# Splitting the routing step on ScalarE: router-query copies and GELU become two pipeline steps with separate semaphores

A Trainium2 kernel in raw Bass, reviewed for correctness before it was run.

## The reference

~~~python
import numpy as np
import jax
import jax.numpy as jnp
def _softmax(x, axis=-1):
    return jax.nn.softmax(x, axis=axis)
def _gelu(x):
    return jax.nn.gelu(x, approximate=True)
def _silu(x):
    return jax.nn.silu(x)
def _sigmoid(x):
    return jax.nn.sigmoid(x)
def _layernorm(x, axis=-1, eps=1e-05):
    m = jnp.mean(x, axis=axis, keepdims=True)
    v = jnp.var(x, axis=axis, keepdims=True)
    return (x - m) / jnp.sqrt(v + eps)
def _scatter_add(tgt, idx, src, axis=0):
    return tgt.at[idx].add(src)
def _segment_sum(src, seg, n):
    return jax.ops.segment_sum(src, seg, n)
kernel_name = 'mk_decoder_preln_d1_seqx_r2_4d025f'
def setup_inputs(seed: int=0):
    np.random.seed(seed)
    _w = jnp.asarray
    def _rec_inputs():
        import jax
        import jax.numpy as jnp
        _rk = jax.random.key(seed)
        x = 0.0002417 + 0.9998 * jax.random.normal(jax.random.fold_in(_rk, 1), (32, 224, 512), jnp.float32)
        _lenS = 224 - jax.random.randint(jax.random.fold_in(_rk, 7), (32,), 0, max(1, 224 // 4) + 1, jnp.int32)
        _lenS2 = 750 - jax.random.randint(jax.random.fold_in(_rk, 8), (32,), 0, max(1, 750 // 4) + 1, jnp.int32)
        _ctx_1024P = jax.random.normal(jax.random.fold_in(_rk, 11), (32, 16, 512), jnp.float32)
        _ctx_1024c = jax.random.dirichlet(jax.random.fold_in(_rk, 511), 0.3 * jnp.ones((16,), jnp.float32), (32, 750))
        _ctx_1024t = jnp.einsum('bsk,bkd->bsd', _ctx_1024c, _ctx_1024P)
        _ctx_1024t = _ctx_1024t * jax.lax.rsqrt(jnp.mean(jnp.square(_ctx_1024t)) + 1e-12) * 0.953939
        ctx_1024 = 7.22013e-05 + 1.00017 * (_ctx_1024t + 0.3 * jax.random.normal(jax.random.fold_in(_rk, 611), (32, 750, 512), jnp.float32))
        return (x, ctx_1024)
    x, ctx_1024 = _rec_inputs()
    def _L0_attn_setup():
        import jax, jax.numpy as jnp
        import numpy as np
        NUM_HEADS = 16
        key = jax.random.key(seed)
        ks = jax.random.split(key, 6)
        B, S, D = (2, 1024, 512)
        x = jax.random.normal(ks[0], (B, S, D), dtype=jnp.float32)
        s = 1.0 / np.sqrt(D)
        Wq = jax.random.normal(ks[1], (D, D), dtype=jnp.float32) * s
        Wk = jax.random.normal(ks[2], (D, D), dtype=jnp.float32) * s
        Wv = jax.random.normal(ks[3], (D, D), dtype=jnp.float32) * s
        Wff = jax.random.normal(ks[4], (D, D), dtype=jnp.float32) * s
        bff = jax.random.normal(ks[5], (D,), dtype=jnp.float32) * 0.01
        return {'x': x, 'Wq': Wq, 'Wk': Wk, 'Wv': Wv, 'Wff': Wff, 'bff': bff}
    _L0_attn_all = _L0_attn_setup()
    _L0_attn_in = {k: v for k, v in _L0_attn_all.items() if k in ('Wq', 'Wk', 'Wv', 'Wff', 'bff')}
    del _L0_attn_all
    def _L0_xattn_setup():
        import jax, jax.numpy as jnp
        import numpy as np
        D_MODEL = 512
        B, S = (4, 1024)
        key = jax.random.key(seed)
        ks = jax.random.split(key, 10)
        s = 1.0 / np.sqrt(D_MODEL)
        return {'k': jax.random.normal(ks[0], (B, S, D_MODEL), jnp.float32), 'v': jax.random.normal(ks[1], (B, S, D_MODEL), jnp.float32), 'q': jax.random.normal(ks[2], (B, S, D_MODEL), jnp.float32), 'Wk': jax.random.normal(ks[3], (D_MODEL, D_MODEL), jnp.float32) * s, 'Wv': jax.random.normal(ks[4], (D_MODEL, D_MODEL), jnp.float32) * s, 'bv': jnp.zeros((D_MODEL,), jnp.float32), 'Wq': jax.random.normal(ks[5], (D_MODEL, D_MODEL), jnp.float32) * s, 'bq': jnp.zeros((D_MODEL,), jnp.float32), 'Wo': jax.random.normal(ks[6], (D_MODEL, D_MODEL), jnp.float32) * s, 'bo': jnp.zeros((D_MODEL,), jnp.float32)}
    _L0_xattn_all = _L0_xattn_setup()
    _L0_xattn_in = {k: v for k, v in _L0_xattn_all.items() if k in ('Wk', 'Wv', 'bv', 'Wq', 'bq', 'Wo', 'bo')}
    del _L0_xattn_all
    def _L0_ffn_setup():
        import math
        import jax, jax.numpy as jnp
        import numpy as np
        B, S, H, BOT, RD, N, K = (4, 1024, 512, 128, 48, 2048, 8)
        key = jax.random.key(seed)
        ks = jax.random.split(key, 12)
        hidden_states = jax.random.normal(ks[0], (B, S, H), jnp.float32)
        q_proj_w = jax.random.normal(ks[1], (BOT, H), jnp.float32) * (1.0 / math.sqrt(H))
        router_w = jax.random.normal(ks[2], (RD, BOT), jnp.float32) * (1.0 / math.sqrt(BOT))
        aux_keys = jax.random.normal(ks[3], (N, BOT), jnp.float32) * 0.01
        aux_values = jax.random.normal(ks[4], (N, H), jnp.float32) * 0.02
        reliability_mask = jax.random.uniform(ks[5], (N,), jnp.float32)
        unc_w1 = jax.random.normal(ks[6], (H // 4, H), jnp.float32) * (1.0 / math.sqrt(H))
        unc_b1 = jnp.zeros((H // 4,), jnp.float32)
        unc_w2 = jax.random.normal(ks[7], (1, H // 4), jnp.float32) * 0.02
        unc_b2 = jnp.zeros((1,), jnp.float32)
        gate_w1 = jnp.asarray(0.5, jnp.float32)
        gate_bias = jnp.asarray(-1.0, jnp.float32)
        return {'hidden_states': hidden_states, 'q_proj_w': q_proj_w, 'router_w': router_w, 'aux_keys': aux_keys, 'aux_values': aux_values, 'reliability_mask': reliability_mask, 'unc_w1': unc_w1, 'unc_b1': unc_b1, 'unc_w2': unc_w2, 'unc_b2': unc_b2, 'gate_w1': gate_w1, 'gate_bias': gate_bias}
    _L0_ffn_all = _L0_ffn_setup()
    _L0_ffn_in = {k: v for k, v in _L0_ffn_all.items() if k in ('q_proj_w', 'router_w', 'aux_keys', 'aux_values', 'reliability_mask', 'unc_w1', 'unc_b1', 'unc_w2', 'unc_b2', 'gate_w1', 'gate_bias')}
    del _L0_ffn_all
    return {'x': x, 'ctx_1024': ctx_1024, 'L0_attn_Wq': _L0_attn_in['Wq'], 'L0_attn_Wk': _L0_attn_in['Wk'], 'L0_attn_Wv': _L0_attn_in['Wv'], 'L0_attn_Wff': _L0_attn_in['Wff'], 'L0_attn_bff': _L0_attn_in['bff'], 'L0_xattn_Wk': _L0_xattn_in['Wk'], 'L0_xattn_Wv': _L0_xattn_in['Wv'], 'L0_xattn_bv': _L0_xattn_in['bv'], 'L0_xattn_Wq': _L0_xattn_in['Wq'], 'L0_xattn_bq': _L0_xattn_in['bq'], 'L0_xattn_Wo': _L0_xattn_in['Wo'], 'L0_xattn_bo': _L0_xattn_in['bo'], 'L0_ffn_q_proj_w': _L0_ffn_in['q_proj_w'], 'L0_ffn_router_w': _L0_ffn_in['router_w'], 'L0_ffn_aux_keys': _L0_ffn_in['aux_keys'], 'L0_ffn_aux_values': _L0_ffn_in['aux_values'], 'L0_ffn_reliability_mask': _L0_ffn_in['reliability_mask'], 'L0_ffn_unc_w1': _L0_ffn_in['unc_w1'], 'L0_ffn_unc_b1': _L0_ffn_in['unc_b1'], 'L0_ffn_unc_w2': _L0_ffn_in['unc_w2'], 'L0_ffn_unc_b2': _L0_ffn_in['unc_b2'], 'L0_ffn_gate_w1': _L0_ffn_in['gate_w1'], 'L0_ffn_gate_bias': _L0_ffn_in['gate_bias']}
def reference(x, ctx_1024, L0_attn_Wq, L0_attn_Wk, L0_attn_Wv, L0_attn_Wff, L0_attn_bff, L0_xattn_Wk, L0_xattn_Wv, L0_xattn_bv, L0_xattn_Wq, L0_xattn_bq, L0_xattn_Wo, L0_xattn_bo, L0_ffn_q_proj_w, L0_ffn_router_w, L0_ffn_aux_keys, L0_ffn_aux_values, L0_ffn_reliability_mask, L0_ffn_unc_w1, L0_ffn_unc_b1, L0_ffn_unc_w2, L0_ffn_unc_b2, L0_ffn_gate_w1, L0_ffn_gate_bias):
    import jax
    import jax.numpy as jnp
    def _L0_attn_ref(x, Wq, Wk, Wv, Wff, bff):
        import jax, jax.numpy as jnp
        import numpy as np
        NUM_HEADS = 16
        B, S, D = x.shape
        H = NUM_HEADS
        Dh = D // H
        q = x @ Wq.T * (1.0 / jnp.sqrt(jnp.asarray(D, x.dtype)))
        k = x @ Wk.T
        v = x @ Wv.T
        q = q.reshape(B, S, H, Dh)
        k = k.reshape(B, S, H, Dh)
        v = v.reshape(B, S, H, Dh)
        scores = jnp.einsum('bqhd,bkhd->bhqk', q, k)
        attn = jax.nn.softmax(scores, axis=-1)
        out = jnp.einsum('bhqk,bkhd->bqhd', attn, v).reshape(B, S, D)
        return out @ Wff.T + bff
    def _L0_xattn_ref(k, v, q, Wk, Wv, bv, Wq, bq, Wo, bo):
        import jax, jax.numpy as jnp
        import numpy as np
        D_MODEL = 512
        B, S = (4, 1024)
        kp = jnp.einsum('bsd,ed->bse', k, Wk)
        vp = jnp.einsum('bsd,ed->bse', v, Wv) + bv
        qp = jnp.einsum('bsd,ed->bse', q, Wq) + bq
        scale = 1.0 / jnp.sqrt(jnp.float32(kp.shape[-1]))
        scores = jnp.einsum('bqd,bkd->bqk', qp, kp) * scale
        probs = jax.nn.softmax(scores, axis=-1)
        ctx = jnp.einsum('bqk,bkd->bqd', probs, vp)
        return jnp.einsum('bqd,ed->bqe', ctx, Wo) + bo
    def _L0_ffn_ref(hidden_states, q_proj_w, router_w, aux_keys, aux_values, reliability_mask, unc_w1, unc_b1, unc_w2, unc_b2, gate_w1, gate_bias):
        import math
        import jax, jax.numpy as jnp
        import numpy as np
        B, S, H, BOT, RD, N, K = (4, 1024, 512, 128, 48, 2048, 8)
        query = jnp.einsum('bsh,dh->bsd', hidden_states, q_proj_w)
        rq = jnp.einsum('bsd,rd->bsr', query, router_w)
        rk = jnp.einsum('nd,rd->nr', aux_keys, router_w)
        scores = jnp.einsum('bsr,nr->bsn', rq, rk) / math.sqrt(RD)
        scores = scores + reliability_mask[None, None, :]
        top_scores, top_idx = jax.lax.top_k(scores, K)
        mean = hidden_states.mean(axis=-1, keepdims=True)
        variance = ((hidden_states - mean) ** 2).mean(axis=-1)
        log_var = jnp.log1p(variance)
        normalized_var = log_var / (log_var.mean() + 1e-06)
        h1 = jax.nn.gelu(jnp.einsum('bsh,fh->bsf', hidden_states, unc_w1) + unc_b1, approximate=False)
        learned = (jnp.einsum('bsf,of->bso', h1, unc_w2) + unc_b2)[..., 0]
        uncertainty = jnp.clip(normalized_var * 0.5 + jax.nn.sigmoid(learned) * 2.5, 0.0, 5.0)
        gate = jax.nn.sigmoid(gate_w1 * uncertainty + gate_bias)
        w = jax.nn.softmax(top_scores, axis=-1)
        v = aux_values[top_idx]
        agg = jnp.einsum('bsk,bskh->bsh', w, v)
        out = hidden_states + gate[..., None] * agg
        return out
    x = x + _L0_attn_ref(_layernorm(x, axis=-1), L0_attn_Wq, L0_attn_Wk, L0_attn_Wv, L0_attn_Wff, L0_attn_bff)
    x = x + _L0_xattn_ref(ctx_1024, ctx_1024, _layernorm(x, axis=-1), L0_xattn_Wk, L0_xattn_Wv, L0_xattn_bv, L0_xattn_Wq, L0_xattn_bq, L0_xattn_Wo, L0_xattn_bo)
    x = x + _L0_ffn_ref(_layernorm(x, axis=-1), L0_ffn_q_proj_w, L0_ffn_router_w, L0_ffn_aux_keys, L0_ffn_aux_values, L0_ffn_reliability_mask, L0_ffn_unc_w1, L0_ffn_unc_b1, L0_ffn_unc_w2, L0_ffn_unc_b2, L0_ffn_gate_w1, L0_ffn_gate_bias)
    return x
_drawn_inputs = setup_inputs
def setup_inputs(seed=0):
    import zlib
    import numpy as np
    out = dict(_drawn_inputs(seed))
    spreads = {'L0_xattn_bv': (0.0, 0.1),
     'L0_xattn_bq': (0.0, 0.45),
     'L0_xattn_bo': (0.0, 0.1),
     'L0_ffn_unc_b1': (0.0, 0.8)}
    factors = {'L0_attn_Wq': 3.088,
     'L0_attn_Wk': 3.016,
     'L0_attn_bff': 6.089,
     'L0_ffn_q_proj_w': 8.0,
     'L0_ffn_router_w': 8.0,
     'L0_ffn_aux_keys': 8.0,
     'L0_ffn_aux_values': 8.0,
     'L0_ffn_unc_w1': 8.0,
     'L0_ffn_unc_w2': 8.0}
    for name, (base, spread) in spreads.items():
        noise = np.random.default_rng([zlib.crc32(name.encode()), seed]).standard_normal(out[name].shape)
        drawn = base * np.exp(spread * noise) if base else spread * noise
        out[name] = jnp.asarray(drawn.astype(out[name].dtype))
    for name, factor in factors.items():
        out[name] = (out[name] * factor).astype(out[name].dtype)
    return out
~~~

## The kernel before

This version passed the check below.

Parts that the change does not touch are left out, as marked.

~~~python
from contextlib import ExitStack
import concourse.bass as bass
from concourse import mybir
F32 = mybir.dt.float32
F32R = mybir.dt.float32r
U32 = mybir.dt.uint32
ALL = slice(None)
ALU = mybir.AluOpType
ACT = mybir.ActivationFunctionType
AX_X = mybir.AxisListType.X
AX_XY = mybir.AxisListType.XY
P = 128
B, S, D = 32, 224, 512
C = D // P
T, R = 2, S // 2
H = 16
DH = D // H
HB = P // DH
NB = H // HB
SK = 750
KC = 6
KP = SK // KC
HK = SK // 2
N, K8, RD = 2048, 8, 48
BOT = 128
LO = 64
RS = LO + RD
RK = RS + 1
KG = 2
SLOTS = 2
PARTS = K8 // KG
CHUNKS = T * PARTS
BANK = 512
EPS = 1e-5
BANKS = {"A": 4, "X": 2, "F": 2}
ORDER = (
    ("A", "score", 0), ("N", "stat", 0), ("A", "share", 0), ("X", "enter", 0), ("X", "enter", 1), ("A", "qk", 2),
    ("G", "gather", 1), ("N", "root", 0), ("X", "stat", 0), ("X", "root", 0), ("X", "norm", 0), ("A", "value", 0),
    ("N", "spread", 0), ("X", "turn", 0), ("F", "stat", 0), ("G", "sum", 2), ("A", "prob", 0), ("F", "root", 0),
    ("F", "norm", 0), ("X", "query", 0), ("G", "sum", 3), ("A", "score", 1), ("G", "gather", 2), ("F", "turn", 0),
    ("A", "share", 1), ("X", "score", 0), ("A", "qk", 3), ("G", "sum", 4), ("X", "score", 1), ("N", "center", 0),
    ("F", "route", 0), ("X", "prob", 0), ("A", "mix", 0), ("A", "prob", 1), ("F", "learn", 0), ("F", "score", 0),
    ("G", "sum", 5), ("A", "mix", 1), ("X", "prob", 1), ("F", "score", 1), ("A", "score", 2), ("F", "top", 0),
    ("G", "gather", 3), ("A", "share", 2), ("X", "mix", 0), ("X", "mix", 1), ("G", "sum", 6), ("A", "prob", 2),
    ("F", "score", 2), ("A", "score", 3), ("G", "sum", 7), ("X", "out", 0), ("F", "score", 3), ("A", "share", 3),
    ("X", "out", 1), ("A", "mix", 2), ("A", "prob", 3), ("F", "top", 1), ("F", "gather", 0), ("Q", "qk", 0),
    ("R", "load", 0), ("F", "sum", 0), ("Q", "qk", 1), ("A", "mix", 3), ("R", "bias", 0), ("F", "sum", 1),
)
LAST = (
    ("G", "gather", 1, 29), ("Z", "load", 14, 31), ("X", "enter", 0, 31), ("X", "enter", 1, 31),
    ("Z", "load", 11, 31), ("X", "stat", 0, 31), ("X", "root", 0, 31), ("X", "norm", 0, 31), ("X", "turn", 0, 31),
    ("Z", "load", 16, 31), ("Z", "load", 10, 31), ("X", "query", 0, 31), ("F", "stat", 0, 30), ("F", "root", 0, 30),
    ("F", "norm", 0, 30), ("G", "sum", 2, 29), ("F", "turn", 0, 30), ("G", "sum", 3, 29), ("G", "gather", 2, 29),
    ("Z", "load", 17, 31), ("X", "score", 0, 31), ("Z", "load", 6, 31), ("F", "route", 0, 30), ("Z", "load", 2, 31),
    ("Z", "load", 3, 31), ("Z", "load", 0, 31), ("G", "sum", 4, 29), ("X", "score", 1, 31), ("F", "learn", 0, 30),
    ("Z", "load", 9, 31), ("G", "sum", 5, 29), ("G", "gather", 3, 29), ("F", "score", 0, 30), ("Z", "load", 4, 31),
    ("X", "prob", 0, 31), ("F", "score", 1, 30), ("X", "prob", 1, 31), ("G", "sum", 6, 29), ("Z", "load", 7, 31),
    ("F", "top", 0, 30), ("F", "score", 2, 30), ("X", "mix", 0, 31), ("G", "sum", 7, 29), ("F", "gather", 0, 30),
    ("Z", "load", 8, 31), ("Z", "load", 1, 31), ("X", "mix", 1, 31), ("Z", "load", 18, 31), ("F", "score", 3, 30),
    ("Z", "load", 12, 31), ("F", "top", 1, 30), ("Z", "load", 15, 31), ("G", "sum", 0, 30), ("X", "out", 0, 31),
    ("X", "out", 1, 31), ("G", "sum", 1, 30), ("G", "gather", 1, 30), ("F", "stat", 0, 31), ("F", "root", 0, 31),
    ("F", "norm", 0, 31), ("Z", "load", 5, 31), ("Z", "log", 0, 31), ("Z", "gate", 0, 31), ("Z", "load", 13, 31),
    ("G", "sum", 2, 30), ("Z", "scale", 0, 31), ("Z", "scale", 1, 31), ("G", "sum", 3, 30), ("G", "gather", 2, 30),
    ("Z", "scale", 2, 31), ("F", "turn", 0, 31), ("F", "route", 0, 31), ("G", "sum", 4, 30), ("Z", "load", 25, 31),
    ("Z", "scale", 3, 31), ("Z", "scale", 4, 31), ("Z", "scale", 5, 31), ("F", "learn", 0, 31), ("G", "sum", 5, 30),
    ("G", "gather", 3, 30), ("Z", "scale", 6, 31), ("Z", "gate", 1, 31), ("F", "score", 0, 31), ("F", "score", 1, 31),
    ("F", "top", 0, 31), ("Z", "load", 28, 31), ("Z", "scale", 7, 31), ("Z", "load", 19, 31), ("Z", "scale", 8, 31),
    ("Z", "load", 27, 31), ("G", "sum", 6, 30), ("Z", "load", 21, 31), ("Z", "load", 23, 31), ("F", "score", 2, 31),
    ("Z", "scale", 9, 31), ("Z", "load", 22, 31), ("Z", "scale", 10, 31), ("G", "sum", 7, 30), ("F", "gather", 0, 31),
    ("F", "score", 3, 31), ("F", "top", 1, 31), ("Z", "scale", 11, 31), ("Z", "load", 20, 31), ("Z", "scale", 12, 31),
    ("Z", "scale", 13, 31), ("Z", "scale", 14, 31), ("G", "sum", 0, 31), ("G", "sum", 1, 31), ("G", "gather", 1, 31),
    ("Z", "scale", 15, 31), ("G", "sum", 2, 31), ("Z", "scale", 16, 31), ("G", "sum", 3, 31), ("G", "gather", 2, 31),
    ("G", "sum", 4, 31), ("Z", "scale", 17, 31), ("Z", "scale", 18, 31), ("Z", "scale", 19, 31), ("G", "sum", 5, 31),
    ("G", "gather", 3, 31), ("Z", "scale", 20, 31), ("Z", "load", 24, 31), ("Z", "scale", 21, 31),
    ("Z", "scale", 22, 31), ("Z", "scale", 23, 31), ("Z", "scale", 24, 31), ("G", "sum", 6, 31),
    ("Z", "load", 26, 31), ("Z", "scale", 25, 31), ("Z", "scale", 26, 31), ("Z", "scale", 27, 31),
    ("Z", "scale", 28, 31), ("Z", "scale", 29, 31), ("G", "sum", 7, 31), ("Z", "scale", 30, 31),
    ("Z", "scale", 31, 31),
)
FILLS = {("A", "qk"): 1, ("A", "value"): 2 * T, ("A", "score"): HB, ("A", "prob"): 2 * T,
         ("A", "mix"): 1,
         ("X", "enter"): 1, ("X", "turn"): 2, ("X", "query"): 2, ("X", "score"): 2, ("X", "prob"): 2,
         ("X", "mix"): 1, ("X", "out"): 1,
         ("F", "turn"): 2, ("F", "route"): 1, ("F", "learn"): 1, ("F", "score"): 2}
EXTRA_PREC = ((("N", "stat", 0), ("F", "turn", 0)), (("N", "stat", 0), ("X", "prob", 0)), (("X", "enter", 1), ("N", "center", 0)),
              (("N", "center", 0), ("A", "mix", 0)))
FIRST = (("N", "stat", 0), ("N", "root", 0), ("N", "spread", 0), ("W", "mean", 0), ("N", "center", 0), ("W", "split", 0),
         ("W", "mean", 1), ("W", "mean", 2), ("W", "split", 1), ("W", "split", 2), ("W", "keys", 0),
         ("W", "keys", 1), ("Q", "qk", 0), ("Q", "qk", 1), ("W", "keys", 2))
SETUP = {0: (("W", "keys", 3),),
         1: (("W", "router", 0), ("W", "route", 0), ("W", "m2", 0),),
         5: (("W", "m2", 1), ("W", "wff", 0), ("W", "m2", 2),),
         8: (("W", "m2", 3), ("W", "cb", 0), ("W", "m1", 0),),
# ... lines 94 to 96 left out
FILL = {}
JOBS = {"A": 0, "X": 0, "F": 0}
# ... lines 99 to 103 left out
N_STEPS, A_STEPS, X_STEPS, F_STEPS, G_STEPS = 3, 8, 5, 5, 12
MOMENTS = 3
def build(nc, x, ctx, attn_wq_t, attn_wk_t, attn_wv_t, attn_wff_t, attn_bff, x_wk, x_wv, x_bv, x_wq, x_bq,
# ... lines 107 to 109 left out
    with stack:
        def sb(name, shape, dt=F32):
            return stack.enter_context(nc.sbuf_tensor(name, shape, dt))
        def sem(name):
            return stack.enter_context(nc.semaphore(name))
        agg_dram = nc.dram_tensor("agg_scratch", [B, S, D], F32).ap()
        moments_dram = nc.dram_tensor("moments_scratch", [B, R, T], F32).ap()
        cb_dram = nc.dram_tensor("cb_scratch", [1, D], F32).ap()
# ... lines 118 to 127 left out
        rk = sb("rk", [RK, N], F32R)
        routeT = sb("routeT", [P, C, RS])
        unc1T = sb("unc1T", [P, C, BOT])
        ident = sb("ident", [P, P])
# ... lines 132 to 167 left out
        pxT = pT[0:KP, :, :]
        xnfT = pT[:, 0:C, :]
        xmax = sb("xmax", [R, T])
        xsum = sb("xsum", [R, T, 2])
        xrec = sb("xrec", [R, T])
        x2 = sb("x2", [R, T, D])
        rq = (sb("rq_hi", [RK, S], F32R), sb("rq_lo", [RK, S], F32R))
        sc = sb("sc", [P, N])
        h1 = sc[0:BOT, 0:S]
        top = sb("top", [R, T, K8])
        ntop = sb("ntop", [R, T])
# ... lines 179 to 195 left out
        psA = stack.enter_context(nc.psum_tensor("psA", [P, BANKS["A"], BANK], F32))
        psX = stack.enter_context(nc.psum_tensor("psX", [P, BANKS["X"], BANK], F32))
        psF = stack.enter_context(nc.psum_tensor("psF", [P, BANKS["F"], BANK], F32))
# ... lines 199 to 206 left out
        split = sem("split")
        look_up_loaded = sem("look_up_loaded")
        setup_full, setup_drained = sem("setup_full"), sem("setup_drained")
        const_step, const_ready = sem("const_step"), sem("const_ready")
        small_step, setup_hi, keys_split = sem("small_step"), sem("setup_hi"), sem("keys_split")
        waited = sem("waited")
        x_loaded, xt_loaded, xr_loaded, ctx_loaded, cxT_loaded = (sem(f"{n}_loaded") for n in ("x", "xt", "xr", "ctx", "cxT"))
        moments_stored, moments_spread, cb_stored = sem("moments_stored"), sem("moments_spread"), sem("cb_stored")
        xt_scaled, xT_split, xr_biased = sem("xt_scaled"), sem("xT_split"), sem("xr_biased")
        x1_normed, x1_biased = sem("x1_normed"), sem("x1_biased")
        rooted = {s: sem(f"{s}_rooted") for s in "NXF"}
        var_step, var_taken = sem("var_step"), sem("var_taken")
        x2_normed, base_ready, base_stored = sem("x2_normed"), sem("base_ready"), sem("base_stored")
        a_maxed, a_exped, a_shared, x_maxed = sem("a_maxed"), sem("a_exped"), sem("a_shared"), sem("x_maxed")
        sc_searched, top_ready, top_exped = sem("sc_searched"), sem("top_ready"), sem("top_exped")
        gathered = [sem(f"gathered{k}") for k in range(SLOTS)]
        summed, agg_stored = sem("summed"), sem("agg_stored")
        xT_hi, qk_hi, rq_hi, uT_hi, oT_hi = (sem(f"{n}_hi") for n in ("xT", "qk", "rq", "uT", "oT"))
        m2_hi, wff_hi, wff_split = sem("m2_hi"), sem("wff_hi"), sem("wff_split")
        small_loaded, mask_loaded = sem("small_loaded"), sem("mask_loaded")
        steps = {s: sem(f"dve_step_{s}") for s in "NAXFG"}
        log_done, lsum_spread, mean_full = sem("log_done"), sem("lsum_spread"), sem("mean_full")
        tail_step, gate_ready = sem("tail_step"), sem("gate_ready")
        logit_done, clip_ready = sem("logit_done"), sem("clip_ready")
        def wait(eng, s, value):
            if not (isinstance(value, int) and value <= 0):
                eng.wait_ge(s, value)
        def apart(eng):
            eng.sem_inc(waited, 1)
        def bank(s, j):
            return ps[s][:, j % banks[s], :]
        def spare(n):
            return (psX, psF)[n // 2 % 2][:, n % 2, :]
        def nth(s, j, b):
            return jobs[s] // banks[s] * b + j // banks[s]
        def head_job(k, h):
            first = FILL["A", "score", k]
            return first + (h - first) % HB
        def wait_free(eng, s, j, b):
            wait(eng, drained[s][j % banks[s]], nth(s, j, b))
        def wait_full(eng, s, j, b):
            wait(eng, full[s][j % banks[s]], nth(s, j, b) + 1)
        def wait_drained(eng, s, j, b):
            wait(eng, drained[s][j % banks[s]], nth(s, j, b) + 1)
        def with_setup():
            n = 0
# ... lines 253 to 301 left out
        CENTERED = 3
        KEYED, ROUTED = CENTERED + 4, CENTERED + 5
        WEIGHED, BIASED = ROUTED + 4, ROUTED + 5
        FOLDED, FILLED = BIASED + 4, BIASED + 5
        SMALL, LOOK_UPS = 8, 4
# ... lines 307 to 317 left out
        LATE = len(late)
        DIRECT, WHOLE = B - 3, B - 2
        base = {WHOLE: base30, WHOLE + 1: x2}
        GATED = (slice(0, T * (B - 1)), slice(T * (B - 1), T * B))
# ... lines 322 to 328 left out
        def _(sp):
# ... lines 330 to 365 left out
            def next_ctx(b, part):
                if part == 0 or (isinstance(b, int) and b == B - 1):
                    return
                wait_full(sp, "X", FILL["X", "mix", 1], b)
                if not (isinstance(b, int) and b + 3 >= B):
                    load_x(b + 3)
# ... lines 372 to 377 left out
            def spread_moments(b, _):
                sp.wait_ge(moments_stored, 16 * (b + 1))
                wait(sp, xt_scaled, b)
                sp.dma_start(spread[:, :], row(moments_dram, b).rearrange("r t -> (r t)").partition_broadcast(P))\
                    .then_inc(moments_spread, 16)
# ... lines 383 to 410 left out
            def load_agg(_, n):
# ... lines 412 to 418 left out
                elif k < 13:
                    wait_full(sp, "A", FILL["A", "mix", NB - 1], B - 1)
                elif k < 17:
                    wait_drained(sp, "X", FILL["X", "enter", 1], B - 1)
# ... lines 423 to 426 left out
                elif k < 24:
                    wait_full(sp, "X", FILL["X", "mix", 1], B - 1)
                else:
                    wait_drained(sp, "X", FILL["X", "out", 1], B - 1)
# ... lines 431 to 442 left out
        def _(pool):
# ... lines 444 to 453 left out
            nc.gpsimd.memset(rq[1][:, :].bitcast(F32), 0.0)
            nc.gpsimd.memset(rq[0][:, :].bitcast(F32), 1.0).then_inc(const_ready, 1)
            def bias_x(b, _):
                pool.wait_ge(xr_loaded, 16 * (b + 1))
# ... lines 458 to 465 left out
            def add_base(b, _):
                pool.wait_ge(x2_normed, b + 1)
                dst = x2
                if isinstance(b, int) and b >= WHOLE:
                    dst = base[b]
                    wait_full(pool, "A", FILL["A", "mix", NB - 1], B - 1)
                nc.gpsimd.tensor_tensor(dst[:, :, :], x2[:, :, :], xnf[:, :, :], ALU.add).then_inc(base_ready, 1)
                nc.gpsimd.tensor_tensor(var_part[:, :], mv["F"][:, :, 1], rstd["F"][:, :], ALU.mult).then_inc(var_step, 1)
                pool.wait_ge(var_step, b + 1)
                nc.gpsimd.tensor_tensor(columns(var_all, b), var_part[:, :], rstd["F"][:, :], ALU.mult).then_inc(var_taken, 1)
            def norm_root(s):
                def step(b, _):
                    pool.wait_ge(steps[s], per_batch[s] * b + MOMENTS)
                    if s == "N":
                        wait(pool, moments_stored, 16 * b)
                    apart(pool)
                    nc.gpsimd.tensor_tensor(rstd[s][:, :], ve[s][:, :], power[:, :], ALU.pow).then_inc(rooted[s], 1)
                return step
            def gather(b, c):
                t, part = divmod(c, PARTS)
                pool.wait_ge(sc_searched, T * b + t + 1)
                wait(pool, summed, CHUNKS * b + c + 1 - SLOTS)
                apart(pool)
                for k in range(KG):
# ... lines 490 to 511 left out
        def _(act):
# ... lines 513 to 517 left out
            act.dma_start(rwT[:, 0:RD], router_w_t).then_inc(look_up_loaded, 16)
            act.dma_start(rwT[:, LO:RS], router_w_t).then_inc(look_up_loaded, 16)
            act.dma_start(qw, q_proj_w).then_inc(look_up_loaded, 16)
            act.dma_start(unc1T[:, :, :], unc_w1_t.rearrange("(c p) f -> p c f", p=P)).then_inc(look_up_loaded, 16)
# ... lines 522 to 532 left out
            def copy_out(s, j, b, dst, src):
                wait_full(act, s, j, b)
                nc.scalar.copy(dst, src).then_inc(drained[s][j % banks[s]], 1)
            def chunks(s, j):
                return bank(s, j)[:, 0:2 * S].rearrange("p (c s) -> p c s", c=2)
            def moments_taken(b):
                outside = isinstance(b, int) and b >= B
                act.wait_ge(steps["N"], N_STEPS * B if outside else N_STEPS * b + 1)
            def turn(s, name, dst):
                def step(b, _):
                    if s == "F":
# ... lines 544 to 548 left out
            def center_hi(b, _):
                act.wait_ge(xt_scaled, b + 1)
                wait_full(act, "A", max(FILL["A", "value", 0] + 2 * T - 1, FILL["A", "qk", NB - 1]), b - 1)
                nc.scalar.copy(xT[0][:, :, :], centered[:, :, :]).then_inc(xT_hi, 1)
            def qk(b, k):
                j = FILL["A", "qk", k]
                wait_full(act, "A", j, b)
                nc.scalar.copy(qkT[0][:, k % 2, :], bank("A", j)[:, 0:2 * S]).then_inc(qk_hi, 1)
            def value(b, _):
                for t in range(T):
# ... lines 559 to 562 left out
            def exp_scores(b, k):
                if k >= 1:
                    wait_full(act, "A", FILL["A", "prob", k - 1] + 2 * T - 1, b)
                for t in range(T):
                    for h in range(HB):
                        if t == 0 and h % 2 == 0:
                            act.wait_ge(a_maxed, 2 * NB * b + 2 * k + h // 2 + 1)
                        last = nc.scalar.activation(pa[:, t, h, :], psA[0:R, h, t * S:(t + 1) * S], ACT.Exp,
                                                    bias=nmax[:, k % 2, h, t:t + 1], accum_out=rsum[:, k, t, h:h + 1])
                        if t == T - 1:
                            last.then_inc(drained["A"][h], 1)
                    if t < T - 1:
                        last.then_inc(a_exped, 1)
            def probs_turned(b, k):
                for t in range(T):
                    for c in range(T):
                        j = FILL["A", "prob", k] + T * t + c
                        copy_out("A", j, b, paT[:, c, :, t * R:(t + 1) * R],
                                 bank("A", j)[0:R, 0:HB * R].rearrange("p (h q) -> p h q", h=HB))
            def mixed(b, k):
                j = FILL["A", "mix", k]
                wait_full(act, "A", j, b)
                nc.scalar.copy(oT[0][:, k, :], bank("A", j)[:, 0:S]).then_inc(oT_hi, 1)
            def query(b, _):
                for j in range(2):
# ... lines 588 to 591 left out
                    for k in range(2):
                        c = 2 * j + k
                        last = nc.scalar.activation(gT[:, c, :], bank("X", job)[:, k * S:(k + 1) * S],
                                                    ACT.Identity, bias=gb[:, c:c + 1])
                    last.then_inc(drained["X"][job % banks["X"]], 1)
            def x_exp(b, t):
                if t == 0:
                    wait(act, base_ready, b)
                act.wait_ge(x_maxed, T * b + t + 1)
                for j in range(2):
                    job = FILL["X", "score", t] + j
                    nc.scalar.activation(px[:, t, j * HK:(j + 1) * HK], bank("X", job)[0:R, 0:HK], ACT.Exp,
                                         bias=xmax[:, t:t + 1], accum_out=xsum[:, t, j:j + 1])\
                        .then_inc(drained["X"][job % banks["X"]], 1)
            def x_probs_turned(b, t):
                if t == 0:
                    moments_taken(b + 2)
                j = FILL["X", "prob", t]
                copy_out("X", j, b, pxT[:, 0:3, t * R:(t + 1) * R],
                         bank("X", j)[0:KP, 0:3 * R].rearrange("p (j q) -> p j q", j=3))
            def x_mixed(b, part):
                j = FILL["X", "mix", part]
                wait_full(act, "X", j, b)
                nc.scalar.copy(uT[0][:, 2 * part:2 * part + 2, :], chunks("X", j)).then_inc(uT_hi, 1)
            def route(b, _):
                j = FILL["F", "route", 0]
                wait(act, sc_searched, T * b)
                if isinstance(b, int) and b == 0:
                    act.wait_ge(const_ready, 3)
                wait_full(act, "F", j, b)
                nc.scalar.copy(rq[0][0:RD, :], bank("F", j)[0:RD, 0:S])
                nc.scalar.copy(rq[0][LO:RS, :], bank("F", j)[LO:RS, 0:S])
                nc.scalar.activation(h1, bank("F", j)[:, S:2 * S], ACT.Gelu, bias=b1c[:, 0:1]).then_inc(rq_hi, 1)
            def f_score(b, part):
                t, half = divmod(part, 2)
                if half == 0:
                    wait(act, sc_searched, T * b + t)
                for n in (2 * half, 2 * half + 1):
                    j = FILL["F", "score", part] + n % 2
                    copy_out("F", j, b, sc[0:R, n * BANK:(n + 1) * BANK], bank("F", j)[0:R, :])
            def f_top(b, t):
                act.wait_ge(top_ready, T * b + t + 1)
                wait(act, summed, CHUNKS * (b - 1) + PARTS * (t + 1))
                nc.scalar.activation(wt[:, t, :], top[:, t, :], ACT.Exp, bias=ntop[:, t:t + 1],
                                     accum_out=wsum[:, t:t + 1]).then_inc(top_exped, 1)
            def split_hi(_, n):
                act.wait_ge(setup_drained, n + 1)
                for c in range(C):
                    nc.scalar.activation((wqT, wkT, wvT)[n][0][:, c, :], staged[n][:, c, :], ACT.Copy,
                                         scale=float(D) ** -0.5 if n == 0 else 1.0).then_inc(setup_hi, 1)
                if n == 2:
                    act.wait_ge(small_loaded, 16 * SMALL)
            def wff_hi_half(*_):
                act.wait_ge(wff_loaded, 16)
                act.wait_ge(keys_split, 2)
                nc.scalar.copy(wffT[0][:, :, :], wff).then_inc(wff_hi, 1)
            def m2_hi_half(_, c):
                act.wait_ge(setup_full, ROUTED + c + 1)
                nc.scalar.copy(m2[0][:, c, :], spare(ROUTED + c)).then_inc(m2_hi, 1)
            def log_var(*_):
                act.wait_ge(var_taken, B)
                nc.scalar.activation(var_all[:, :], var_all[:, :], ACT.Ln, bias=1.0, accum_out=lsum[:, :])\
                    .then_inc(log_done, 1)
            def logits(_, part):
                cols = gate[:, GATED[part]]
                wait_drained(act, "F", FILL["F", "learn", 0], B - 2 + part)
                nc.scalar.activation(cols, cols, ACT.Sigmoid, bias=b2c[:, 0:1]).then_inc(logit_done, 1)
                act.wait_ge(clip_ready, 2 * part + 2)
                nc.scalar.activation(cols, cols, ACT.Sigmoid, scale=gwc[:, 0:1], bias=gbc[:, 0:1]).then_inc(gate_ready, 1)
            def scale(_, n):
                if n >= WHOLE:
                    return
                if n < DIRECT:
                    act.wait_ge(late_loaded[n % LATE], 16 * (n // LATE + 1))
                else:
                    act.wait_ge(summed, CHUNKS * (n + 1))
                act.wait_ge(gate_ready, 1)
                for t in range(T):
                    last = nc.scalar.activation(late_tile[n][:, t, :], late_tile[n][:, t, :], ACT.Copy,
                                                scale=gate[:, T * n + t:T * n + t + 1])
                last.then_inc(scaled, 1)
            pipeline(act, {("Z", "log"): log_var, ("Z", "gate"): logits, ("Z", "scale"): scale,
                           ("W", "split"): split_hi, ("W", "wff"): wff_hi_half, ("W", "m2"): m2_hi_half, ("N", "center"): center_hi, ("A", "mix"): mixed,
                           ("A", "qk"): qk, ("Q", "qk"): qk, ("A", "value"): value, ("A", "score"): exp_scores, ("A", "prob"): probs_turned,
                           ("X", "turn"): turn("X", "turn", xnxT), ("X", "query"): query,
                           ("X", "score"): x_exp, ("X", "prob"): x_probs_turned, ("X", "mix"): x_mixed,
                           ("F", "turn"): turn("F", "turn", xnfT), ("F", "route"): route, ("F", "score"): f_score,
                           ("F", "top"): f_top})
        @block.vector
        def _(dve):
            count = {}
            def mark(s, ins):
                ins.then_inc(steps[s], 1)
                count[s] += 1
            def settle(s, b):
                dve.wait_ge(steps[s], per_batch[s] * b + count[s])
            def statistics(s, b, src):
                count[s] = 0
                for t in range(T):
                    last = nc.vector.bn_stats(stats[s][:, t, :], src[:, t, :])
                mark(s, last)
                settle(s, b)
                apart(dve)
                if s == "F":
                    wait(dve, var_taken, b)
                    apart(dve)
                for t in range(T):
# ... lines 699 to 717 left out
            def x_norm(b, _):
                wait_full(dve, "X", FILL["X", "prob", 1] + 1, b - 1)
                norm("X", b, x1, xnx, x1_normed)
            def f_stat(b, _):
# ... lines 722 to 724 left out
            def f_norm(b, _):
                if isinstance(b, int) and b == B - 1:
                    wait_full(dve, "X", FILL["X", "prob", 1] + 1, b)
                else:
                    wait_full(dve, "X", FILL["X", "turn", 0] + 1, b + 1)
                wait(dve, base_ready, b)
                norm("F", b, x2, xnf, x2_normed)
            def lo(dst, src, hi):
# ... lines 733 to 794 left out
            def x_out(b, t):
                if t == 0:
# ... lines 797 to 804 left out
                    else:
                        wait(dve, base_stored, 16 * b)
                j = FILL["X", "out", t]
                wait_full(dve, "X", j, b)
                nc.vector.scalar_tensor_tensor(x2[:, t, :], bank("X", j)[0:R, :], xrec[:, t:t + 1], x1[:, t, :],
                                               ALU.mult, ALU.add).then_inc(drained["X"][j % banks["X"]], 1)
            def route(b, _):
                j = FILL["F", "route", 0]
                dve.wait_ge(rq_hi, b + 1)
                lo(rq[1][0:RD, :], bank("F", j)[0:RD, 0:S], rq[0][0:RD, :]).then_inc(drained["F"][j % banks["F"]], 1)
            def learn(b, _):
                j = FILL["F", "learn", 0]
                wait_full(dve, "F", j, b)
                nc.vector.tensor_copy(columns(gate, b), bank("F", j)[0:R, 0:T]).then_inc(drained["F"][j % banks["F"]], 1)
            def f_top(b, t):
# ... lines 820 to 824 left out
                nc.vector.tensor_scalar(ntop[:, t:t + 1], top[:, t, 0:1], -1.0, None, ALU.mult).then_inc(top_ready, 1)
                nc.vector.max_index(idx[:, t, :], top[:, t, :], sc[0:R, :]).then_inc(sc_searched, 1)
                assert t == 0 or count["F"] == F_STEPS
            def g_sum(b, c):
# ... lines 829 to 831 left out
                if part == 0:
# ... lines 833 to 837 left out
                    if isinstance(b, int) and b >= DIRECT:
                        wait_full(dve, "A", FILL["A", "mix", NB - 1], B - 1)
                    else:
                        wait(dve, agg_stored, 16 * (T * b + t))
                else:
                    dve.wait_ge(summed, CHUNKS * b + c)
# ... lines 844 to 877 left out
            def router_split(*_):
# ... lines 879 to 881 left out
                dve.wait_ge(keys_split, 1)
                lo(rk[LO:RK, :], rk32[LO:RK, :], rk[LO:RK, :]).then_inc(keys_split, 1)
            def router_columns(*_):
                src = made_next()[:, 0:C * RD].rearrange("p (c r) -> p c r", c=C)
                nc.vector.tensor_copy(routeT[:, :, 0:RD], src)
                nc.vector.tensor_copy(routeT[:, :, LO:RS], src).then_inc(setup_drained, 1)
            def made_m2(_, c):
                dve.wait_ge(m2_hi, c + 1)
# ... lines 890 to 943 left out
        def _(pe):
# ... lines 945 to 955 left out
            def both(parts, *at):
                return tuple(part[at] for part in parts)
            def turn(s, name, src, ready):
                def step(b, _):
                    ready(b)
# ... lines 961 to 1015 left out
            def mixed(b, k):
                j = FILL["A", "mix", k]
                wait_drained(pe, "A", FILL["A", "prob", k] + 2 * T - 1, b)
                wait_free(pe, "A", j, b)
                for c in range(T):
# ... lines 1021 to 1024 left out
            def enter(b, t):
                if t == 0:
                    if isinstance(b, int) and b == 0:
                        pe.wait_ge(wff_split, 1)
                        pe.wait_ge(setup_drained, FILLED)
                    wait_drained(pe, "A", FILL["A", "mix", NB - 1], b)
                j = FILL["X", "enter", t]
                wait_free(pe, "X", j, b)
                filled("X", j, product3(bank("X", j)[0:R, :], [(both(oT, ALL, c, slice(t * R, (t + 1) * R)), both(wffT, ALL, c, ALL))
                                                               for c in range(C)]))
            def query(b, _):
                wait_drained(pe, "X", FILL["X", "turn", 0] + 1, b)
                for j in range(2):
                    job = FILL["X", "query", 0] + j
# ... lines 1039 to 1054 left out
            def x_probs(b, t):
                for j in range(2):
                    wait_drained(pe, "X", FILL["X", "score", t] + j, b)
                for j in range(2):
                    job = FILL["X", "prob", t] + j
                    wait_free(pe, "X", job, b)
                    for k in range(3):
# ... lines 1062 to 1064 left out
            def x_mix(b, part):
                if part == 0:
                    pe.wait_ge(ctx_loaded, 16 * 2 * (b + 1))
                    for j in range(2):
                        wait_drained(pe, "X", FILL["X", "prob", 1] + j, b)
                job = FILL["X", "mix", part]
                wait_free(pe, "X", job, b)
                for k in range(2):
                    i = 2 * part + k
                    last = product(bank("X", job)[:, k * S:(k + 1) * S],
                                   [(cxv[:, n, i * P:(i + 1) * P], pxT[:, n, :]) for n in range(KC)])
                filled("X", job, last)
            def x_out(b, t):
                if t == 0:
                    wait_drained(pe, "X", FILL["X", "mix", 1], b)
                job = FILL["X", "out", t]
                wait_free(pe, "X", job, b)
                filled("X", job, product3(bank("X", job)[0:R, :], [(both(uT, ALL, c, slice(t * R, (t + 1) * R)), both(m2, ALL, c, ALL))
                                                                   for c in range(C)]))
            def route(b, _):
                wait_drained(pe, "F", FILL["F", "turn", 0] + 1, b)
                j = FILL["F", "route", 0]
                wait_free(pe, "F", j, b)
                product(bank("F", j)[0:RS, 0:S], [(routeT[:, c, :], xnfT[:, c, :]) for c in range(C)])
                filled("F", j, product(bank("F", j)[:, S:2 * S], [(unc1T[:, c, :], xnfT[:, c, :]) for c in range(C)]))
            def learn(b, _):
                wait_drained(pe, "F", FILL["F", "route", 0], b)
                j = FILL["F", "learn", 0]
                wait_free(pe, "F", j, b)
                for t in range(T):
                    last = product(bank("F", j)[0:R, t:t + 1], [(h1[:, t * R:(t + 1) * R], w2c[:, :])])
                filled("F", j, last)
            def f_scores(b, part):
                if isinstance(b, int) and b == 0 and part == 0:
                    pe.wait_ge(keys_split, 2)
                t, half = divmod(part, 2)
                tile = slice(t * R, (t + 1) * R)
                for n in (2 * half, 2 * half + 1):
                    j = FILL["F", "score", part] + n % 2
                    cols = slice(n * BANK, (n + 1) * BANK)
                    wait_free(pe, "F", j, b)
                    filled("F", j, product(bank("F", j)[0:R, :],
                                           [(rq[0][:, tile], rk[:, cols]), (rq[1][:, tile], rk[:, cols])]))
            fills = [0]
            def place():
                wait(pe, setup_drained, fills[0] - 3)
                fills[0] += 1
                return spare(fills[0] - 1)
# ... lines 1113 to 1117 left out
            def router_key(_, n):
                if n == 0:
                    pe.wait_ge(const_ready, 3)
                    pe.wait_ge(keys_loaded, 16)
                    pe.wait_ge(look_up_loaded, 16 * LOOK_UPS)
                product(place()[0:RS, :], [(rwT, keysT[:, n * BANK:(n + 1) * BANK])]).then_inc(setup_full, 1)
            def router_columns(*_):
                dst = place()
# ... lines 1126 to 1150 left out
            pe.wait_ge(const_ready, 1)
            pipeline(pe, {("Z", "log"): log_mean, ("W", "mean"): mean_weight, ("W", "keys"): router_key, ("W", "route"): router_columns,
                          ("W", "m2"): make_m2,
                          ("W", "cb"): make_cb, ("W", "m1"): make_m1, ("W", "gb"): make_gb,
                          ("X", "turn"): turn("X", "turn", xnx, normed(x1_normed)),
                          ("F", "turn"): turn("F", "turn", xnf, normed(x2_normed)),
                          ("A", "qk"): qk, ("Q", "qk"): qk, ("A", "value"): value, ("A", "score"): scores,
                          ("A", "prob"): probs, ("A", "mix"): mixed, ("X", "enter"): enter,
# ... lines 1159 to 1161 left out
_INS = ['x', 'ctx_1024', 'L0_attn_Wq', 'L0_attn_Wk', 'L0_attn_Wv', 'L0_attn_Wff', 'L0_attn_bff', 'L0_xattn_Wk',
# ... lines 1163 to 1165 left out
_TURNED = ('L0_attn_Wq', 'L0_attn_Wk', 'L0_attn_Wv', 'L0_attn_Wff', 'L0_xattn_Wo', 'L0_ffn_router_w', 'L0_ffn_aux_keys',
           'L0_ffn_unc_w1')
def kernel(**inputs):
# ... lines 1169 to 1173 left out
    for name in _INS:
# ... lines 1175 to 1178 left out
        args.append(nc.dram_tensor(f"in_{name}", a.shape, mybir.dt.from_np(a.dtype), kind="ExternalInput").ap())
    a = np.asarray(inputs["ctx_1024"]).reshape(B, KP, KC, C, P).transpose(0, 4, 3, 2, 1)
    arrays["in_ctx_t"] = a = np.ascontiguousarray(a).reshape(B, P, C * SK)
    args.append(nc.dram_tensor("in_ctx_t", a.shape, mybir.dt.from_np(a.dtype), kind="ExternalInput").ap())
    a = np.asarray(inputs["x"]).reshape(B, S, C, P).transpose(0, 3, 2, 1)
    arrays["in_x_t"] = a = np.ascontiguousarray(a).reshape(B, P, C * S)
    args.append(nc.dram_tensor("in_x_t", a.shape, mybir.dt.from_np(a.dtype), kind="ExternalInput").ap())
    out = nc.dram_tensor("out", [B, S, D], F32, kind="ExternalOutput").ap()
# ... lines 1187 to 1189 left out
~~~

## The change

The feed-forward routing step on ScalarE used to copy the router query out of PSUM, run the GELU for the uncertainty branch and only then signal the Vector engine. The change signals `rq_hi` right after the query copies, so the low-half subtraction no longer waits for the GELU. The GELU becomes its own step `("F", "gelu")` with semaphore `h1_ready`, which the tensor engine's `learn` waits for. The wait on `sc_searched` moves with the GELU, because only `h1` shares memory with `sc`.

~~~diff
--- before.py
+++ after.py
@@ -38,9 +38,9 @@
     ("G", "gather", 1), ("N", "root", 0), ("X", "stat", 0), ("X", "root", 0), ("X", "norm", 0), ("A", "value", 0),
     ("N", "spread", 0), ("X", "turn", 0), ("F", "stat", 0), ("G", "sum", 2), ("A", "prob", 0), ("F", "root", 0),
     ("F", "norm", 0), ("X", "query", 0), ("G", "sum", 3), ("A", "score", 1), ("G", "gather", 2), ("F", "turn", 0),
     ("A", "share", 1), ("X", "score", 0), ("A", "qk", 3), ("G", "sum", 4), ("X", "score", 1), ("N", "center", 0),
-    ("F", "route", 0), ("X", "prob", 0), ("A", "mix", 0), ("A", "prob", 1), ("F", "learn", 0), ("F", "score", 0),
+    ("F", "route", 0), ("F", "gelu", 0), ("X", "prob", 0), ("A", "mix", 0), ("A", "prob", 1), ("F", "learn", 0), ("F", "score", 0),
     ("G", "sum", 5), ("A", "mix", 1), ("X", "prob", 1), ("F", "score", 1), ("A", "score", 2), ("F", "top", 0),
     ("G", "gather", 3), ("A", "share", 2), ("X", "mix", 0), ("X", "mix", 1), ("G", "sum", 6), ("A", "prob", 2),
     ("F", "score", 2), ("A", "score", 3), ("G", "sum", 7), ("X", "out", 0), ("F", "score", 3), ("A", "share", 3),
     ("X", "out", 1), ("A", "mix", 2), ("A", "prob", 3), ("F", "top", 1), ("F", "gather", 0), ("Q", "qk", 0),
@@ -50,9 +50,9 @@
     ("G", "gather", 1, 29), ("Z", "load", 14, 31), ("X", "enter", 0, 31), ("X", "enter", 1, 31),
     ("Z", "load", 11, 31), ("X", "stat", 0, 31), ("X", "root", 0, 31), ("X", "norm", 0, 31), ("X", "turn", 0, 31),
     ("Z", "load", 16, 31), ("Z", "load", 10, 31), ("X", "query", 0, 31), ("F", "stat", 0, 30), ("F", "root", 0, 30),
     ("F", "norm", 0, 30), ("G", "sum", 2, 29), ("F", "turn", 0, 30), ("G", "sum", 3, 29), ("G", "gather", 2, 29),
-    ("Z", "load", 17, 31), ("X", "score", 0, 31), ("Z", "load", 6, 31), ("F", "route", 0, 30), ("Z", "load", 2, 31),
+    ("Z", "load", 17, 31), ("X", "score", 0, 31), ("Z", "load", 6, 31), ("F", "route", 0, 30), ("F", "gelu", 0, 30), ("Z", "load", 2, 31),
     ("Z", "load", 3, 31), ("Z", "load", 0, 31), ("G", "sum", 4, 29), ("X", "score", 1, 31), ("F", "learn", 0, 30),
     ("Z", "load", 9, 31), ("G", "sum", 5, 29), ("G", "gather", 3, 29), ("F", "score", 0, 30), ("Z", "load", 4, 31),
     ("X", "prob", 0, 31), ("F", "score", 1, 30), ("X", "prob", 1, 31), ("G", "sum", 6, 29), ("Z", "load", 7, 31),
     ("F", "top", 0, 30), ("F", "score", 2, 30), ("X", "mix", 0, 31), ("G", "sum", 7, 29), ("F", "gather", 0, 30),
@@ -60,9 +60,9 @@
     ("Z", "load", 12, 31), ("F", "top", 1, 30), ("Z", "load", 15, 31), ("G", "sum", 0, 30), ("X", "out", 0, 31),
     ("X", "out", 1, 31), ("G", "sum", 1, 30), ("G", "gather", 1, 30), ("F", "stat", 0, 31), ("F", "root", 0, 31),
     ("F", "norm", 0, 31), ("Z", "load", 5, 31), ("Z", "log", 0, 31), ("Z", "gate", 0, 31), ("Z", "load", 13, 31),
     ("G", "sum", 2, 30), ("Z", "scale", 0, 31), ("Z", "scale", 1, 31), ("G", "sum", 3, 30), ("G", "gather", 2, 30),
-    ("Z", "scale", 2, 31), ("F", "turn", 0, 31), ("F", "route", 0, 31), ("G", "sum", 4, 30), ("Z", "load", 25, 31),
+    ("Z", "scale", 2, 31), ("F", "turn", 0, 31), ("F", "route", 0, 31), ("F", "gelu", 0, 31), ("G", "sum", 4, 30), ("Z", "load", 25, 31),
     ("Z", "scale", 3, 31), ("Z", "scale", 4, 31), ("Z", "scale", 5, 31), ("F", "learn", 0, 31), ("G", "sum", 5, 30),
     ("G", "gather", 3, 30), ("Z", "scale", 6, 31), ("Z", "gate", 1, 31), ("F", "score", 0, 31), ("F", "score", 1, 31),
     ("F", "top", 0, 31), ("Z", "load", 28, 31), ("Z", "scale", 7, 31), ("Z", "load", 19, 31), ("Z", "scale", 8, 31),
     ("Z", "load", 27, 31), ("G", "sum", 6, 30), ("Z", "load", 21, 31), ("Z", "load", 23, 31), ("F", "score", 2, 31),
@@ -221,8 +221,9 @@
         sc_searched, top_ready, top_exped = sem("sc_searched"), sem("top_ready"), sem("top_exped")
         gathered = [sem(f"gathered{k}") for k in range(SLOTS)]
         summed, agg_stored = sem("summed"), sem("agg_stored")
         xT_hi, qk_hi, rq_hi, uT_hi, oT_hi = (sem(f"{n}_hi") for n in ("xT", "qk", "rq", "uT", "oT"))
+        h1_ready = sem("h1_ready")
         m2_hi, wff_hi, wff_split = sem("m2_hi"), sem("wff_hi"), sem("wff_split")
         small_loaded, mask_loaded = sem("small_loaded"), sem("mask_loaded")
         steps = {s: sem(f"dve_step_{s}") for s in "NAXFG"}
         log_done, lsum_spread, mean_full = sem("log_done"), sem("lsum_spread"), sem("mean_full")
@@ -614,15 +615,18 @@
                 wait_full(act, "X", j, b)
                 nc.scalar.copy(uT[0][:, 2 * part:2 * part + 2, :], chunks("X", j)).then_inc(uT_hi, 1)
             def route(b, _):
                 j = FILL["F", "route", 0]
-                wait(act, sc_searched, T * b)
                 if isinstance(b, int) and b == 0:
                     act.wait_ge(const_ready, 3)
                 wait_full(act, "F", j, b)
                 nc.scalar.copy(rq[0][0:RD, :], bank("F", j)[0:RD, 0:S])
-                nc.scalar.copy(rq[0][LO:RS, :], bank("F", j)[LO:RS, 0:S])
-                nc.scalar.activation(h1, bank("F", j)[:, S:2 * S], ACT.Gelu, bias=b1c[:, 0:1]).then_inc(rq_hi, 1)
+                nc.scalar.copy(rq[0][LO:RS, :], bank("F", j)[LO:RS, 0:S]).then_inc(rq_hi, 1)
+            def gelu(b, _):
+                j = FILL["F", "route", 0]
+                wait(act, sc_searched, T * b)
+                wait_full(act, "F", j, b)
+                nc.scalar.activation(h1, bank("F", j)[:, S:2 * S], ACT.Gelu, bias=b1c[:, 0:1]).then_inc(h1_ready, 1)
             def f_score(b, part):
                 t, half = divmod(part, 2)
                 if half == 0:
                     wait(act, sc_searched, T * b + t)
@@ -674,9 +678,9 @@
                            ("W", "split"): split_hi, ("W", "wff"): wff_hi_half, ("W", "m2"): m2_hi_half, ("N", "center"): center_hi, ("A", "mix"): mixed,
                            ("A", "qk"): qk, ("Q", "qk"): qk, ("A", "value"): value, ("A", "score"): exp_scores, ("A", "prob"): probs_turned,
                            ("X", "turn"): turn("X", "turn", xnxT), ("X", "query"): query,
                            ("X", "score"): x_exp, ("X", "prob"): x_probs_turned, ("X", "mix"): x_mixed,
-                           ("F", "turn"): turn("F", "turn", xnfT), ("F", "route"): route, ("F", "score"): f_score,
+                           ("F", "turn"): turn("F", "turn", xnfT), ("F", "gelu"): gelu, ("F", "route"): route, ("F", "score"): f_score,
                            ("F", "top"): f_top})
         @block.vector
         def _(dve):
             count = {}
@@ -1088,8 +1092,9 @@
                 product(bank("F", j)[0:RS, 0:S], [(routeT[:, c, :], xnfT[:, c, :]) for c in range(C)])
                 filled("F", j, product(bank("F", j)[:, S:2 * S], [(unc1T[:, c, :], xnfT[:, c, :]) for c in range(C)]))
             def learn(b, _):
                 wait_drained(pe, "F", FILL["F", "route", 0], b)
+                pe.wait_ge(h1_ready, b + 1)
                 j = FILL["F", "learn", 0]
                 wait_free(pe, "F", j, b)
                 for t in range(T):
                     last = product(bank("F", j)[0:R, t:t + 1], [(h1[:, t * R:(t + 1) * R], w2c[:, :])])
~~~

## The check

The check is the build for the chip, then a run in the instruction-level simulator with its race detector on. The run must end, and the outputs must be finite and agree with the reference within bounds. The ways it can end:

A. it passes
B. a data race: two accesses to the same memory (SBUF, PSUM or DRAM) that nothing orders, a PSUM bank conflict among them
C. a semaphore race: a wait that different increments can meet, or an increment or clear that is not ordered with a wait and can change what the wait sees
D. deadlock or hang: instructions wait on each other for ever, whether the build finds the cycle, the simulator stops, or the run times out
E. NaN or inf turns up in an output or on the way
F. wrong values: finite, but they differ from the reference by more than the check allows
G. a read of memory that was never written or still holds another tile's data, or an access out of bounds
H. the build refuses the kernel: no space, an operand or instruction that the hardware rules do not allow, or a check of the builder such as low-precision accumulation
I. the chip stops the program with an error

## The review, before the run

The change touches one PSUM bank (the `route` job of "F"), `rq`, `h1` (an alias of `sc`), and the semaphores `rq_hi`, `h1_ready`, `sc_searched` and `drained["F"]`.

**Job and bank numbers.** Per batch, "F" has turn 0–1, route 2, learn 3 and score 4–11. With two banks, route and the first score job share bank 0, and learn sits in bank 1. `("F", "gelu")` adds no fill, like `("F", "stat")`, so the numbering should hold.

**Least trusted: bank 0 of psF between ScalarE and VectorE.**
- Before, `rq_hi` was attached to the GELU. VectorE's `dve.wait_ge(rq_hi, b + 1)` therefore put `lo(rq[1][0:RD, :], bank("F", j)[0:RD, 0:S], ...)` after ScalarE's last read of the bank.
- Now `rq_hi` comes from the second copy, and ScalarE goes straight on to the GELU over `bank("F", j)[:, S:2 * S]`. Its two waits are normally already met. VectorE has passed `f_top(b-1, 1)` in its own order before it reaches `route(b)`, and the bank was already full for the copies.
- `lo` reads partitions 0–47, columns 0–223. The GELU reads partitions 0–127, columns 224–447. The columns are disjoint, but both lie in one 2 KiB bank and share quadrants 0 and 1.
- Both are released by completion of the same copy, and each takes a few hundred nanoseconds, so they overlap every batch. No semaphore orders them in either direction.
- The Trainium skill's page "PSUM — Partial Sum Buffer" counts ScalarE read against VectorE read in one bank and quadrant as a collision, disjoint columns included. It gives wrong data and an error on the chip.
- Other hi/lo pairs (`qk_hi`, `m2_hi`) make VectorE wait for ScalarE's last read of the bank. The score maxima are handed over by whole bank pairs (`h // 2`). This is the one visible place where both read a bank unordered.
- The remaining doubt is whether the detector treats two reads as a bank conflict.

**Reuse of bank 0 by TensorE.** `drained` no longer implies that the GELU has finished. The next writer is score job 4. TensorE reaches it only after `learn`, which executes `pe.wait_ge(h1_ready, b + 1)`. Safe.

**`h1` written, then read.** `learn` now waits on `h1_ready`, which the GELU increments once per batch. Counts match: increment b+1 against wait b+1. Safe.

**`h1` over `sc`.** `wait(act, sc_searched, T * b)` stays ahead of the GELU. `f_score` writes `sc` later on ScalarE, after a full signal that TensorE gives after `learn`. Safe.

**`rq[0]` overwritten without the `sc_searched` wait.** ScalarE's `f_score(b-1, 3)` waited for jobs 10 and 11 to be full, so TensorE had finished reading `rq`. `wait_full` of route repeats this. VectorE's earlier read of `rq[0]` is ordered through `drained`, TensorE and ScalarE. Safe.

**`rq[1]` overwritten.** VectorE waits for `rq_hi`, which follows those same ScalarE waits. Safe.

**`const_ready`.** The wait for Pool's memsets of `rq` stays in `route`, before the first copy. Safe.

**`pT` aliases.** ScalarE still waits for the route job to be full before it writes `pxT`, so TensorE is done with `xnfT`. Safe.

**Schedule.** `gelu` follows `route` at all three places: ORDER, and LAST for batches 30 and 31. ScalarE's dictionary has the entry, so there are 32 increments for 32 waits. No new cycle appears: the GELU waits only on the previous batch's search and for the route job to be full, as `route` did.

**Semaphores and numerics.** `h1_ready` has one producer and one waiter. One more semaphore is unlikely to exhaust the 256 on the core, of which some are reserved. The arithmetic is unchanged.

Chances: A 37%, B 55%, C 1%, D 2%, E 1%, F 1%, G 1%, H 1%, I 1%.

Forecast: B

## The result

The version failed with a data race.

~~~text
PsumBankConflict: PSUM bank conflict (core 0): DVE READ(psF) and the earlier Activation READ(psF) both use PSUM bank 6, partitions 0-31, and nothing orders them: the earlier instruction is Activation instruction #215 and engine DVE is only synchronized with Activation instructions through #214. Two engines may not access one 2048-byte PSUM bank within the same 32-partition quadrant at the same time, reads included and whether or not their bytes overlap (here partitions 0-127 on Activation and 0-47 on DVE): the bank is one single-ported RAM per partition and the hardware does not arbitrate. On trn2 the NEFF runs to completion and NRT reports TRAINIUM_NC_ERROR_TYPE_PSUM_COLLISION (NRT_EXEC_COMPLETED_WITH_ERR, code 1004), a colliding read can return corrupted data and a colliding Activation or DVE write is mostly dropped; measured for every pairing of a PE write, an Activation read or write and a DVE read or write in one block, clean across quadrants and across banks. Order the two with a semaphore wait, or put them on different banks. (neuron-cc's scheduler fences such pairs, in a pass concourse does not run; Tile serializes the accesses to each PSUM bank.)
Prior Instruction I-1530 : ACT Activation wait:S[F_full0]>=2 out=[dt.float32@sc_set:[[2048, 128], [1, 224]]] in=[dt.float32@psF_set+224:[[1024, 128], [1, 224]], dt.float32@b1c_set:[[1, 128], [1, 1]], 1, 0] func=ActivationFunctionType.Gelu  update:S[h1_ready]++1
Current Instruction I-2871 : DVE TensorTensor wait:S[rq_hi]>=1 out=[dt.float32r@rq_lo_set:[[224, 48], [1, 224]]] in=[dt.float32@psF_set:[[1024, 48], [1, 224]], dt.float32@rq_hi_set:[[224, 48], [1, 224]]] op=AluOpType.subtract  update:S[F_drained0]++1
~~~

## The repair

A later version passed the same check. Against the failing version:

~~~diff
--- before.py
+++ after.py
@@ -618,19 +618,19 @@
                 j = FILL["F", "route", 0]
                 if isinstance(b, int) and b == 0:
                     act.wait_ge(const_ready, 3)
                 wait_full(act, "F", j, b)
                 nc.scalar.copy(rq[0][0:RD, :], bank("F", j)[0:RD, 0:S])
                 nc.scalar.copy(rq[0][LO:RS, :], bank("F", j)[LO:RS, 0:S]).then_inc(rq_hi, 1)
             def gelu(b, _):
                 j = FILL["F", "route", 0]
                 wait(act, sc_searched, T * b)
-                wait_full(act, "F", j, b)
+                wait_drained(act, "F", j, b)
                 nc.scalar.activation(h1, bank("F", j)[:, S:2 * S], ACT.Gelu, bias=b1c[:, 0:1]).then_inc(h1_ready, 1)
             def f_score(b, part):
                 t, half = divmod(part, 2)
                 if half == 0:
                     wait(act, sc_searched, T * b + t)
                 for n in (2 * half, 2 * half + 1):
                     j = FILL["F", "score", part] + n % 2
                     copy_out("F", j, b, sc[0:R, n * BANK:(n + 1) * BANK], bank("F", j)[0:R, :])
             def f_top(b, t):
~~~

## Why

The fault is that the last ScalarE read of one PSUM bank was moved to after the semaphore on which VectorE starts its own read of that bank.

In the earlier kernel `rq_hi` was incremented by the GELU, the third ScalarE read of the route bank. VectorE's `dve.wait_ge(rq_hi, b + 1)` in `route` then placed its subtraction after all three reads. The change attaches `.then_inc(rq_hi, 1)` to the second copy and puts the GELU into its own step, signalled by `h1_ready`. Only TensorE's `learn` waits for `h1_ready`. Before the subtraction nothing tells VectorE that the GELU has finished, and before the GELU nothing tells ScalarE that the subtraction has finished.

**The values in the message**
- The route job is "F" job 2, after two turn jobs. With two banks it falls in bank 0 of `psF`. `psA` takes four banks and `psX` two, so this is PSUM bank 6.
- The GELU carries `wait:S[F_full0]>=2`. That is `nth` + 1 = 2 // 2 + 1 for `b` = 0. The copies before it had waited for the same fill, so this wait holds nothing back.
- At `b` = 0 the value of `wait(act, sc_searched, T * b)` is 0, and the printed instruction carries no such wait.
- The subtraction carries `wait:S[rq_hi]>=1`. The tool says VectorE is synchronized with ScalarE through #214 and that the GELU is #215. So #214 fits the copy that increments `rq_hi`.

The GELU reads partitions 0-127 at offset 224. The subtraction reads partitions 0-47 from column 0. No byte is shared, but quadrants 0 and 1 of the bank are. The tool reports partitions 0-31 and counts reads.

**The repair.** It changes one line: `wait_full(act, "F", j, b)` in `gelu` becomes `wait_drained(act, "F", j, b)`. For `b` = 0 this waits for `drained["F"][0]` to reach 2. The first increment comes from the turn copy of job 0, presumably, since that body is left out. The second comes from the subtraction in VectorE's `route`, through `.then_inc(drained["F"][j % banks["F"]], 1)`. The GELU therefore starts after VectorE's read has completed.

This is a real ordering and not merely a quieter report: the two reads can no longer overlap. The earlier order is reversed, and VectorE's subtraction still does not wait for the GELU. No cycle arises from the new wait itself, because `rq_hi` is incremented by a copy that precedes the GELU in ScalarE's order. The repaired version passed. The full wait is not lost either: the subtraction depends on `rq_hi`, whose copies already waited for the fill.

The schedule entries, the `sc_searched` wait and `pe.wait_ge(h1_ready, b + 1)` in `learn` are the same in the failing and the passing version, so none of them had to be undone for the check to pass. The `h1_ready` wait remains needed: `drained` alone no longer shows that the GELU has written `h1`.

The evidence does not settle whether the change saves time, or how often the two reads would coincide in time.

## On a chip

Yes, whenever the two reads overlap in time: the Trainium skill's page "PSUM — Partial Sum Buffer" reports that a ScalarE read and a VectorE read in one bank and quadrant raise PSUM_COLLISION (status 1004) and mostly return wrong data, even at disjoint columns. Whether they would overlap in this kernel is not run; no order in the code prevents it.

## The review in hindsight

The review was right and gave the right letter. The deciding step was to ask what `rq_hi` had guaranteed before it moved: it put `lo` "after ScalarE's last read of the bank". The review then compared bank and quadrant instead of columns, and found partitions 0–47 against 0–127 in one bank.

Its stated doubt, whether the detector counts two reads, is closed by the message: "reads included and whether or not their bytes overlap".

One step claims too much: "so they overlap every batch". It assumes that the GELU starts directly after the copy. The Trainium skill's page "ScalarE: Activation LUTs" places GELU in a different table set from exp, and a set switch costs about 2.7 µs, so a table load could delay the GELU past VectorE's short read. The forecast did not need that claim, because the missing order is enough for the checker.

## What to carry to other kernels

When a semaphore increment moves to an earlier instruction, list every access that the old position ordered, including those whose data the waiter never uses. For PSUM, compare bank and 32-partition quadrant rather than columns, and count read against read on ScalarE and VectorE. When one step becomes two on the same bank, check that a semaphore orders the second step against the other engine's use of the bank, in one direction or the other; a wait for the fill does not order it against another reader of that fill.
